# A change to a kernel

A Trainium2 kernel in Tile for eight cores. Each change is traced through the code before it is run; then its result is given, and at the end why.

## The inputs

The reference program's inputs, by name, type and shape, before any split over the cores:

~~~text
x: bfloat16 [2708, 512]
adj: bfloat16 [2708, 2708]
L0_gnn_W: bfloat16 [512, 512]
L0_gnn_b: bfloat16 [512]
L2_gnn_W_sa: bfloat16 [512, 512]
L2_gnn_a_sa: bfloat16 [1, 1024]
L2_gnn_W_gcnb: bfloat16 [512, 512]
L2_gnn_b_gcnb: bfloat16 [512]
L2_gnn_Wa: bfloat16 [1, 1024]
L2_gnn_ba: bfloat16 [1]
L2_gnn_Wb: bfloat16 [1, 1024]
L2_gnn_bb: bfloat16 [1]
L3_gnn_weight: bfloat16 [512, 512]
~~~

## The kernel

This version passes the check below.

~~~python
import math
from concourse import bass, mybir
from concourse.kernels.custom_comms.operand import DstId, remote_transfer
from concourse.libnrt import PhysicalAddress, get_dma_mask_from_physical, logical_to_physical_core_id
BF = mybir.dt.bfloat16
F16 = mybir.dt.float16
F32 = mybir.dt.float32
A = mybir.AluOpType
AF = mybir.ActivationFunctionType
N = 2708
D = 512
NT = 22
OWN = 339
ROWS = [(0, 128), (128, 128), (256, 83)]
PIECES = [(0, 8), (8, 16), (16, 22)]
E_SHIFT = 64.0
def kt(t):
    return 128 if t < 16 else 112 if t < NT - 1 else 100
def k0(t):
    return 128 * t if t < 16 else 2048 + 112 * (t - 16)
def input_shard_spec():
    return {}
def kernel(tc, ins, outs):
    nc = tc.nc
    x, adj, out = ins["x"], ins["adj"], outs[0]
    groups = [list(range(8))]
    from contextlib import ExitStack
    with ExitStack() as es:
        cpool = es.enter_context(tc.sbuf_pool(name="const", bufs=1))
        wk = es.enter_context(tc.sbuf_pool(name="work", bufs=2))
        pp = es.enter_context(tc.psum_pool(name="ps", bufs=8))
        def const(shape, dt, name):
            return cpool.tile(shape, dt, name=name)
        def bank(dt=F32):
            return pp.tile([128, 512 if dt == F32 else 1024], dt, name="bank", tag="bank")
        yg = cpool.tile([128, NT, D], F16, name="yg", tag="yg")
        x1g = cpool.tile([128, NT, D], F16, name="x1g", tag="x1g")
        x2g = const([128, NT, D], F16, "x2g")
        bag = const([128, NT, D], BF, "bag")
        srg = const([128, NT], F32, "srg")
        ces = ExitStack()
        cc = ces.enter_context(
            tc.collective(
                replica_groups=groups,
                shared_outs=[yg[:], x1g[:], x2g[:], bag[:], srg[:]],
                sems=15,
            )
        )
        sem_i = [0]
        E = mybir.EngineType
        es.enter_context(tc.manual_schedule(engines={E.PE, E.DVE, E.Activation, E.Pool, E.SP}))
        def gather(dst, src, p, width):
            nonlocal cc
            sem = cc.sems[sem_i[0]]
            sem_i[0] += 1
            t0, t1 = PIECES[p]
            q, m = (16, 128) if p < 2 else (14, 84)
            d = dst[: 8 * q, t0:t1, :] if width > 1 else dst[: 8 * q, t0:t1]
            pat = "R (c q) f -> S (q R) c f" if width > 1 else "R (c q) f -> S (q R) (c f)"
            inc = cc.remote_dma_broadcast_einops(d, src[:m], remote_sem=sem, repeat=pat, sizes={"q": q})
            cc.wait_inc(sem, inc, acquire=[d])
        warm = const([128, 1], F32, "warm")
        w0n = cpool.tile([128, 4, D], BF, name="w0n", tag="wn")
        nc.scalar.dma_start(out=w0n[:], in_=ins["L0_gnn_W"][:].rearrange("(t p) f -> p t f", p=128))
        pid = nc.sync.partition_id()
        pid = nc.s_assert_within(nc.sync.snap(pid), 0, 7)
        lrow = nc.s_assert_within(nc.sync.snap(pid - (pid // 4) * 4 + 2704), 2704, 2707)
        av = adj[0:2704, :].rearrange("(m r) f -> r m f", r=8)
        xv = x[0:2704, :].rearrange("(m r) f -> r m f", r=8)
        natall = cpool.tile([128, 3, N], BF, name="natall", tag="nat")
        nat = [natall[:, i, :] for i in range(3)]
        xo = [cpool.tile([128, D], BF, name=f"xo{i}", tag=f"xo{i}") for i in range(3)]
        for i, (o, n) in enumerate(ROWS):
            m = min(n, 338 - o)
            if i < 2:
                nc.sync.dma_start(out=xo[i][:m], in_=xv[bass.ds(pid, 1), o : o + m, :])
            if i == 1:
                nc.sync.dma_start(out=xo[2][:82], in_=xv[bass.ds(pid, 1), 256:338, :])
                nc.sync.dma_start(out=xo[2][82:83], in_=x[bass.ds(lrow, 1), :])
            nc.sync.dma_start(out=nat[i][:m], in_=av[bass.ds(pid, 1), o : o + m, :])
            if m < n:
                nc.sync.dma_start(out=nat[i][m:n], in_=adj[bass.ds(lrow, 1), :])
        b0b = const([128, D], BF, "b0b")
        nc.sync.dma_start(out=b0b[:], in_=ins["L0_gnn_b"][:].unsqueeze(0).broadcast_to([128, D]))
        nc.vector.memset(warm[:], 0.0)
        nc.scalar.activation(warm[:], warm[:], AF.Sqrt)
        identb = const([128, 128], BF, "identb")
        nc.gpsimd.memset(identb[:], 0.0)
        nc.gpsimd.affine_select(
            out=identb[:], in_=identb[:], pattern=[[-1, 128]], compare_op=A.not_equal, fill=1.0, base=0,
            channel_multiplier=1,
        )
        identh = const([128, 128], F16, "identh")
        nc.gpsimd.tensor_copy(identh[:], identb[:])
        onesh = const([128, 128], F16, "onesh")
        nc.vector.memset(onesh[:], 1.0)
        ones16 = const([128, 1], F16, "ones16")
        nc.vector.memset(ones16[:], 16.0)
        eps = const([128, 1], F32, "eps")
        nc.vector.memset(eps[:], 1e-5)
        nhalf = const([128, 1], F32, "nhalf")
        nc.gpsimd.memset(nhalf[:], -0.5)
        nc.vector.memset(srg[:], 0.0)
        adjT = const([128, NT, OWN], BF, "adjT")
        nc.vector.memset(adjT[96:128, 16:22, :], 0.0)
        def last_rows(w, rhs, between):
            o, n = ROWS[2]
            sT = wk.tile([128, 4, 83], F16, name="sT", tag="sT", bufs=1)
            def turn(f):
                nc.tensor.transpose(tr[:n, f * 128 : f * 128 + 128], sT[:, f, :], identh[:])
            for f in range(4):
                av = bank()
                for t in range(NT):
                    k = kt(t)
                    nc.tensor.matmul(
                        av[:, :n], rhs[:k, t, f * 128 : f * 128 + 128], w[:k, t, o : o + n],
                        start=t == 0, stop=t == NT - 1,
                    )
                nc.scalar.copy(sT[:, f, :], av[:, :n])
            between()
            tr = bank(F16)
            for f in range(4):
                turn(f)
            return tr
        def zt():
            return wk.tile([128, D], F32, name="z", tag="z", bufs=4)
        def small(name, w=1):
            return wk.tile([128, w], F32, name=name, tag=name, bufs=4)
        def rpow(dst, src):
            nc.gpsimd.tensor_tensor(dst, src, nhalf[: src.shape[0]], A.pow)
        def w3_half(h):
            pb = bank(BF)
            for k in range(2):
                f = 2 * h + k
                for o in range(4):
                    c = k * 512 + o * 128
                    nc.tensor.transpose(pb[:, c : c + 128], w3n[:, o, f * 128 : f * 128 + 128], identb[:])
            return pb
        pbw = bank()
        for _ in range(7):
            nc.tensor.matmul(
                pbw[:], onesh[:], onesh[:].unsqueeze(1).broadcast_to([128, 4, 128]), start=True, stop=True
            )
        w0t = cpool.tile([128, 4, D], BF, name="w0t", tag="wt")
        incT = const([128, NT, OWN], F16, "incT")
        scr = incT[:, 0:8, :].rearrange("p a b -> p (a b)")[:, 0:N]
        rs3 = const([128, 3], F32, "rs3")
        d3 = const([128, 3], F32, "d3")
        c3 = const([128, 3], F32, "c3")
        nc.vector.memset(c3[:], 1.0)
        nc.vector.memset(rs3[:], 1.0)
        dd = [d3[:, i : i + 1] for i in range(3)]
        ys = [cpool.tile([128, D], F16, name=f"ys{i}", tag=f"ys{i}") for i in range(3)]
        nc.vector.memset(ys[2][64:96], 0.0)
        xT = cpool.tile([128, 4, OWN], BF, name="xT", tag="xT")
        act_copy, dve_copy = nc.scalar.copy, nc.vector.tensor_copy
        def nat_transposes(i, a, b, eng):
            o, n = ROWS[i]
            pb = bank(BF)
            for t in range(a, b):
                k = kt(t)
                c = (t - a) * 128
                nc.tensor.transpose(pb[:k, c : c + n], nat[i][:n, k0(t) : k0(t) + k], identb[:n, :n])
            pv = pb[:].rearrange("p (a b) -> p a b", a=8)
            if b < NT:
                eng(adjT[:, a:b, o : o + n], pv[:, : b - a, :n])
            else:
                eng(adjT[:112, a : b - 1, o : o + n], pv[:112, : b - 1 - a, :n])
                eng(adjT[:100, b - 1, o : o + n], pv[:100, b - 1 - a, :n])
        def count(i):
            n = ROWS[i][1]
            nc.vector.tensor_scalar(scr[:n], nat[i][:n], 0.0, 0.0, A.is_gt, A.add, accum_out=c3[:n, i : i + 1])
        def row_sum(i):
            n = ROWS[i][1]
            nc.vector.tensor_scalar(scr[:n], nat[i][:n], 1.0, 1.0, A.mult, A.add, accum_out=rs3[:n, i : i + 1])
            rpow(dd[i][:n], rs3[:n, i : i + 1])
        def x_transposes(i, eng):
            o, n = ROWS[i]
            pb = bank(BF)
            for f in range(4):
                nc.tensor.transpose(pb[:, f * 128 : f * 128 + n], xo[i][:n, f * 128 : f * 128 + 128], identb[:n, :n])
            eng(xT[:, :, o : o + n], pb[:, 0:512].rearrange("p (a b) -> p a b", a=4)[:, :, 0:n])
        yacc = [None] * 3
        def y_matmul(i):
            o, n = ROWS[i]
            yacc[i] = bank()
            for f in range(4):
                nc.tensor.matmul(yacc[i][:n], xT[:, f, o : o + n], w0t[:, f, :], start=f == 0, stop=f == 3)
        def y_out(i):
            n = ROWS[i][1]
            nc.scalar.activation(ys[i][:n], yacc[i][:n], AF.Identity, scale=dd[i][:n])
            gather(yg, ys[i], i, D)
        for h, eng in ((0, act_copy), (1, dve_copy)):
            pb = bank(BF)
            for k in range(2):
                f = 2 * h + k
                for o in range(4):
                    c = k * 512 + o * 128
                    nc.tensor.transpose(pb[:, c : c + 128], w0n[:, o, f * 128 : f * 128 + 128], identb[:])
            eng(w0t[:, 2 * h : 2 * h + 2, :], pb[:].rearrange("p (a b) -> p a b", a=2))
        x_transposes(0, act_copy)
        y_matmul(0)
        row_sum(0)
        x_transposes(1, act_copy)
        x_transposes(2, act_copy)
        y_out(0)
        nat_transposes(0, 0, 8, act_copy)
        row_sum(1)
        nat_transposes(0, 8, 16, dve_copy)
        y_matmul(1)
        nat_transposes(0, 16, 22, act_copy)
        y_out(1)
        nat_transposes(1, 0, 8, dve_copy)
        y_matmul(2)
        row_sum(2)
        nat_transposes(1, 8, 16, act_copy)
        nat_transposes(1, 16, 22, dve_copy)
        y_out(2)
        acc0 = [bank() for _ in range(2)] + [None]
        def rows_t(acc, w, rhs, i, ts):
            o, n = ROWS[i]
            for t in ts:
                k = kt(t)
                nc.tensor.matmul(acc[:n], w[:k, t, o : o + n], rhs[:k, t, :], start=t == 0, stop=t == NT - 1)
        def part_rows(acc, w, rhs, i, p):
            rows_t(acc, w, rhs, i, range(*PIECES[p]))
        part_rows(acc0[0], adjT, yg, 0, 0)
        nat_transposes(2, 0, 8, act_copy)
        count(0)
        count(1)
        nat_transposes(2, 8, 16, dve_copy)
        nat_transposes(2, 16, 22, act_copy)
        part_rows(acc0[1], adjT, yg, 1, 0)
        junk = const([1, 8], F16, "junk")
        nc.sync.dma_start(out=junk[:], in_=ys[2][0:1, 0:8])
        alb = const([128, 2, D], BF, "alb")
        nc.sync.dma_start(
            out=alb[:],
            in_=ins["L2_gnn_a_sa"][:].rearrange("a (k f) -> a k f", k=2).broadcast_to([128, 2, D]),
        )
        wsa = const([128, 4, D], BF, "wsa")
        nc.sync.dma_start(out=wsa[:], in_=ins["L2_gnn_W_sa"][:].rearrange("(t p) f -> p t f", p=128))
        wg = const([128, 4, D], BF, "wg")
        nc.sync.dma_start(out=wg[:], in_=ins["L2_gnn_W_gcnb"][:].rearrange("(t p) f -> p t f", p=128))
        w3n = cpool.tile([128, 4, D], BF, name="w3n", tag="wn")
        nc.sync.dma_start(out=w3n[:], in_=ins["L3_gnn_weight"][:].rearrange("(t p) f -> p t f", p=128))
        wab1 = const([128, 4, 2], BF, "wab1")
        wab2 = const([128, 2, D], BF, "wab2")
        bab = const([128, 2], BF, "bab")
        bgb = const([128, D], BF, "bgb")
        nc.sync.dma_start(out=bgb[:], in_=ins["L2_gnn_b_gcnb"][:].unsqueeze(0).broadcast_to([128, D]))
        for k, (w, b) in enumerate([("L2_gnn_Wa", "L2_gnn_ba"), ("L2_gnn_Wb", "L2_gnn_bb")]):
            with nc.allow_non_contiguous_dma(reason="small weight column"):
                nc.sync.dma_start(
                    out=wab1[:, :, k], in_=ins[w][0, 0:D].rearrange("(t p) -> p t", p=128)
                )
            nc.sync.dma_start(out=wab2[:, k, :], in_=ins[w][:, D : 2 * D].broadcast_to([128, D]))
            nc.sync.dma_start(out=bab[:, k : k + 1], in_=ins[b][:].unsqueeze(0).broadcast_to([128, 1]))
        def stats(z, n):
            st = small("st", 6)
            mv = small("mv", 2)
            nc.vector.bn_stats(st[:n], z[:n])
            nc.vector.bn_aggr(mv[:n], st[:n])
            return mv
        def std_of(mv, n):
            sd = small("sd")
            nc.scalar.activation(sd[:n], mv[:n, 1:2], AF.Sqrt, bias=eps[:n])
            return sd
        def rstd_of(mv, n):
            ve = small("ve")
            rs = small("rs")
            nc.vector.tensor_scalar(ve[:n], mv[:n, 1:2], 1e-5, None, A.add)
            rpow(rs[:n], ve[:n])
            return rs
        part_rows(acc0[0], adjT, yg, 0, 1)
        rows_t(acc0[0], adjT, yg, 0, range(16, 19))
        h3 = const([128, 3], F32, "h3")
        id3 = const([128, 3], F32, "id3")
        ideg = [id3[:, i : i + 1] for i in range(3)]
        hb = const([128, OWN], F16, "hb")
        pre = [cpool.tile([128, D], F32, name=f"pre{i}", tag=f"pre{i}") for i in range(3)]
        def pre_row(i):
            n = ROWS[i][1]
            nc.gpsimd.tensor_tensor(pre[i][:n], xo[i][:n], b0b[:n], A.add)
        def pre_row2(i):
            n = ROWS[i][1]
            dy = zt()
            nc.scalar.activation(dy[:n], ys[i][:n], AF.Identity, scale=dd[i][:n])
            nc.gpsimd.tensor_tensor(pre[i][:n], pre[i][:n], dy[:n], A.add)
        def inc_mask(a, b):
            s = (slice(None), slice(a, b), slice(None))
            nc.vector.tensor_scalar(incT[s], adjT[s], 0.0, None, A.is_gt)
        def inc_mul(a, b):
            s = (slice(None), slice(a, b), slice(None))
            nc.vector.tensor_tensor(
                incT[s], incT[s], hb[:].unsqueeze(1).broadcast_to([128, b - a, OWN]), A.mult
            )
        def inc_add(a, b, eng=nc.vector):
            s = (slice(None), slice(a, b), slice(None))
            eng.tensor_tensor(incT[s], incT[s], adjT[s], A.add)
        count(2)
        for i in range(3):
            pre_row(i)
        pre_row2(0)
        cm = const([128, 3], F32, "cm")
        nc.vector.tensor_scalar(cm[:], c3[:], 1e-24, None, A.max)
        nc.gpsimd.tensor_tensor(h3[:], cm[:], nhalf[:].broadcast_to([128, 3]), A.pow)
        pre_row2(1)
        pre_row2(2)
        inc_mask(0, 8)
        hc = const([128, 3], F32, "hc")
        nc.vector.tensor_scalar(hc[:], h3[:], 60000.0, None, A.min)
        pbh = bank()
        for i, (o, n) in enumerate(ROWS):
            dg = wk.tile([128, 128], F16, name="dgh", tag="dgh", bufs=8)
            nc.vector.tensor_scalar(dg[:n, :n], identb[:n, :n], hc[:n, i : i + 1], None, A.mult)
            nc.tensor.matmul(pbh[:, o : o + n], onesh[:n, :], dg[:n, :n], start=True, stop=True)
        rows_t(acc0[0], adjT, yg, 0, range(19, 22))
        nc.scalar.copy(hb[:], pbh[:, :OWN])
        inc_mask(8, 22)
        x1 = [cpool.tile([128, D], F16, name=f"x1_{i}", tag=f"x1_{i}") for i in range(3)]
        nc.gpsimd.memset(x1[2][64:96], 0.0)
        vcol = const([128, 4, 2], F32, "vcol")
        vb = const([128, 2, D], F16, "vb")
        def v_product(j):
            k, f = 1 - j // 4, j % 4
            pr = wk.tile([128, D], F32, name="vprod", tag="vprod", bufs=2)
            nc.gpsimd.tensor_tensor(pr[:], wsa[:, f, :], alb[:, k, :], A.mult)
            nc.scalar.activation(pr[:], pr[:], AF.Copy, accum_out=vcol[:, f, k : k + 1])
        def l0_end(i, fill, vs=()):
            n = ROWS[i][1]
            z = zt()
            nc.vector.scalar_tensor_tensor(z[:n], acc0[i][:n, :D], dd[i][:n], pre[i][:n], A.mult, A.add)
            mv = stats(z, n)
            sd = std_of(mv, n)
            for v in vs:
                v_product(v)
            fill()
            rs = small("rs")
            nc.vector.reciprocal(rs[:n], sd[:n])
            nc.vector.tensor_scalar(x1[i][:n], z[:n], mv[:n, 0:1], rs[:n], A.subtract, A.mult)
            gather(x1g, x1[i], i, D)
        inc_mul(0, 4)
        v_product(0)
        l0_end(0, lambda: inc_mul(4, 7), (1, 2))
        inc_mul(7, 8)
        inc_add(0, 4)
        part_rows(acc0[1], adjT, yg, 1, 1)
        part_rows(acc0[1], adjT, yg, 1, 2)
        v_product(3)
        l0_end(1, lambda: inc_add(4, 7), (4, 5))
        inc_add(7, 8)
        inc_mul(8, 16)
        for t in range(12, 16):
            inc_add(t, t + 1, nc.gpsimd)
        acc1 = [bank() for _ in range(2)] + [None]
        acc0[2] = last_rows(adjT, yg, lambda: rows_t(acc1[0], incT, x1g, 0, range(0, 4)))
        rows_t(acc1[0], incT, x1g, 0, range(4, 8))
        part_rows(acc1[1], incT, x1g, 1, 0)
        vdiag = {}
        def v_diag(k):
            for f in range(4):
                dg = wk.tile([128, 128], F16, name="dgh", tag="dgh", bufs=8)
                nc.gpsimd.tensor_tensor(dg[:], identb[:], vcol[:, f, k : k + 1].broadcast_to([128, 128]), A.mult)
                vdiag[k, f] = dg
        l0_end(2, lambda: inc_add(8, 12))
        part_rows(acc1[0], incT, x1g, 0, 1)
        rows_t(acc1[1], incT, x1g, 1, range(8, 12))
        v_product(6)
        v_product(7)
        inc_mul(16, 22)
        inc_add(16, 22)
        v_diag(1)
        v_diag(0)
        dg1 = const([128, 3], F32, "dg1")
        nc.vector.tensor_tensor(dg1[:], c3[:], h3[:], A.mult)
        nc.vector.scalar_tensor_tensor(dg1[:], rs3[:], -1.0, dg1[:], A.add, A.add)
        nc.vector.reciprocal(id3[:], dg1[:])
        scr2 = const([128, D], F16, "scr2")
        x2 = [const([128, D], F16, f"x2_{i}") for i in range(3)]
        sl = [const([128, 1], F32, f"sl{i}") for i in range(3)]
        sr = [const([128, 1], F32, f"sr{i}") for i in range(3)]
        nc.gpsimd.memset(x2[2][64:96], 0.0)
        nc.gpsimd.memset(sr[2][64:96], 0.0)
        slb = const([128, OWN], F16, "slb")
        cl = const([128, 3], F32, "cl")
        nc.gpsimd.memset(cl[:], 1.0)
        xd = [const([128, 2], F32, f"xd{i}") for i in range(3)]
        def dot(i, row, dst):
            n = ROWS[i][1]
            nc.vector.scalar_tensor_tensor(scr2[:n], x2[i][:n], 1.0, row[:n], A.mult, A.mult, accum_out=dst)
        diag = {}
        def sl_slow(i):
            n = ROWS[i][1]
            pr = wk.tile([128, D], F32, name="vprod", tag="vprod", bufs=2)
            nc.gpsimd.tensor_tensor(pr[:n], x2[i][:n], vb[:n, 0, :], A.mult)
            nc.scalar.activation(pr[:n], pr[:n], AF.Copy, accum_out=sl[i][:n])
        def sl_diag(i, eng):
            n = ROWS[i][1]
            dg = wk.tile([128, 128], F16, name="dgs", tag="dgs", bufs=3)
            eng.tensor_tensor(dg[:n, :n], identb[:n, :n], sl[i][:n].broadcast_to([n, n]), A.mult)
            diag[i] = dg
        def sr_dot(i):
            n = ROWS[i][1]
            dot(i, vb[:, 1, :], sr[i][:n])
        def l1_end(i, fill=None):
            n = ROWS[i][1]
            z = zt()
            nc.vector.scalar_tensor_tensor(z[:n], acc1[i][:n, :D], ideg[i][:n], x1[i][:n], A.mult, A.add)
            mv = stats(z, n)
            sd = std_of(mv, n)
            if fill:
                fill()
            rs = small("rs")
            nc.vector.reciprocal(rs[:n], sd[:n])
            nc.vector.tensor_scalar(x2[i][:n], z[:n], mv[:n, 0:1], rs[:n], A.subtract, A.mult)
            gather(x2g, x2[i], i, D)
        def l1_xd(i, k):
            n = ROWS[i][1]
            xdr = small("xdr")
            dot(i, wab2[:, k, :], xdr[:n])
            nc.vector.tensor_scalar(xd[i][:n, k : k + 1], xdr[:n], bab[:n, k : k + 1], 0.5, A.add, A.mult)
        mnz = cpool.tile([128, NT, OWN], F16, name="mnz", tag="nat")
        def mnz_part(a, b):
            nc.vector.tensor_scalar(mnz[:, a:b, :], adjT[:, a:b, :], 0.0, None, A.not_equal)
        mnz_part(0, 22)
        part_rows(acc1[0], incT, x1g, 0, 2)
        rows_t(acc1[1], incT, x1g, 1, range(12, 16))
        for k in (1, 0):
            pb = bank()
            for f in range(4):
                nc.tensor.matmul(pb[:, f * 128 : f * 128 + 128], onesh[:], vdiag[k, f][:], start=True, stop=True)
            nc.scalar.copy(vb[:, k, :], pb[:])
        l1_end(0)
        part_rows(acc1[1], incT, x1g, 1, 2)
        l1_end(1, lambda: sr_dot(0))
        gather(srg, sr[0], 0, 1)
        gacc = [bank() for _ in range(4)]
        GT = cpool.tile([128, 4, OWN], F16, name="GT", tag="GT")
        def g_part(f, p):
            g_t(f, range(*PIECES[p]))
        def g_t(f, ts):
            for t in ts:
                k = kt(t)
                nc.tensor.matmul(
                    gacc[f][:, :OWN], x2g[:k, t, f * 128 : f * 128 + 128], adjT[:k, t, :],
                    start=t == 0, stop=t == NT - 1,
                )
        acc1[2] = last_rows(incT, x1g, lambda: g_t(0, range(0, 3)))
        g_t(0, range(3, 8))
        for f in range(1, 3):
            g_part(f, 0)
        g_t(3, range(0, 4))
        sl_slow(0)
        def fill2():
            sl_slow(1)
            sr_dot(1)
        l1_end(2, fill2)
        dot(2, vb[:, 0, :], sl[2][:83])
        sl_diag(2, nc.vector)
        sl_diag(0, nc.gpsimd)
        sl_diag(1, nc.gpsimd)
        gather(srg, sr[1], 1, 1)
        sr_dot(2)
        gather(srg, sr[2], 2, 1)
        nc.scalar.activation(warm[:], warm[:], AF.Exp)
        pbs = bank()
        def sl_row(i):
            o, n = ROWS[i]
            nc.tensor.matmul(pbs[:, o : o + n], onesh[:n, :], diag[i][:n, :n], start=True, stop=True)
        for i in range(3):
            sl_row(i)
        nc.scalar.copy(slb[:], pbs[:, :OWN])
        g_t(3, range(4, 8))
        eT = incT
        srs = const([128, NT], F32, "srs")
        es2 = const([128, 2, OWN], F32, "es2")
        def e_shift(p):
            a, b = PIECES[p]
            nc.vector.tensor_scalar(srs[:, a:b], srg[:, a:b], -0.01, math.log(E_SHIFT), A.mult, A.add)
        def e_pair(t0):
            k = kt(t0)
            for t in (t0, t0 + 1):
                u = wk.tile([128, OWN], F16, name="u", tag="u", bufs=6)
                nc.vector.tensor_scalar(u[:k], slb[:k], srg[:k, t : t + 1], 0.0, A.add, A.max)
                nc.scalar.activation(eT[:k, t, :], u[:k], AF.Exp, bias=srs[:k, t : t + 1], scale=-0.99)
        def e_mask(t0):
            k = kt(t0)
            s = (slice(0, k), slice(t0, t0 + 2), slice(None))
            nc.vector.tensor_tensor(eT[s], eT[s], mnz[s], A.mult)
            if t0 == 0:
                nc.gpsimd.tensor_copy(es2[:], eT[s])
            else:
                nc.gpsimd.tensor_tensor(es2[:k], es2[:k], eT[s], A.add)
        def gt_out(f):
            nc.vector.tensor_copy(GT[:, f, :], gacc[f][:, :OWN])
        e_shift(0)
        e_pair(0)
        e_pair(2)
        e_mask(0)
        e_pair(4)
        e_mask(2)
        e_pair(6)
        e_mask(4)
        for f in range(4):
            g_part(f, 1)
        e_shift(1)
        e_pair(8)
        e_mask(6)
        e_pair(10)
        e_mask(8)
        e_pair(12)
        e_mask(10)
        e_pair(14)
        for f in range(4):
            g_part(f, 2)
        e_shift(2)
        gt_out(0)
        e_pair(16)
        gt_out(1)
        e_pair(18)
        e_mask(12)
        gt_out(2)
        gt_out(3)
        e_pair(20)
        e_mask(14)
        e_mask(16)
        e_mask(18)
        e_mask(20)
        bwt = cpool.tile([128, 4, D], BF, name="bwt", tag="wt")
        tb = [cpool.tile([128, D], F32, name=f"tb{i}", tag=f"pre{i}") for i in range(3)]
        aa = const([128, 2, 3], F32, "aa")
        ET = cpool.tile([128, 4, OWN], F16, name="ET", tag="xT")
        x3 = [cpool.tile([128, D], F16, name=f"x3_{i}", tag=f"ys{i}") for i in range(3)]
        bas = [cpool.tile([128, D], BF, name=f"bas{i}", tag=f"x1_{i}") for i in range(3)]
        nc.gpsimd.memset(bas[2][64:96], 0.0)
        xb = [None] * 3
        pbb = bank()
        def l2_b(i):
            o, n = ROWS[i]
            xb[i] = bank()
            for f in range(4):
                nc.tensor.matmul(xb[i][:n], GT[:, f, o : o + n], wg[:, f, :], start=f == 0, stop=f == 3)
            for f in range(4):
                nc.tensor.matmul(
                    pbb[:n, 2 * i : 2 * i + 2], GT[:, f, o : o + n], wab1[:, f, :], start=f == 0, stop=f == 3
                )
            nc.scalar.copy(tb[i][:n], xb[i][:n])
        def l2_gates():
            nc.vector.memset(aa[:], 0.0)
            for i in range(3):
                n = ROWS[i][1]
                for k in range(2):
                    nc.scalar.activation(
                        aa[:n, k, i : i + 1], pbb[:n, 2 * i + k : 2 * i + k + 1], AF.Tanh,
                        bias=xd[i][:n, k : k + 1], scale=0.5,
                    )
            nc.vector.tensor_scalar(aa[:], aa[:], 0.5, 0.5, A.mult, A.add)
        def l2_bias():
            for i in range(3):
                n = ROWS[i][1]
                bga = zt()
                nc.scalar.activation(bga[:n], bgb[:n], AF.Identity, scale=aa[:n, 1, i : i + 1])
                nc.vector.scalar_tensor_tensor(tb[i][:n], tb[i][:n], aa[:n, 1, i : i + 1], bga[:n], A.mult, A.add)
        for i in range(3):
            l2_b(i)
        eshb = wk.tile([128, 1024], F16, name="esh", tag="vprod", bufs=2)
        esh = eshb[:, 0 : 2 * OWN].rearrange("p (a b) -> p a b", a=2)
        s3 = const([128, 3], F32, "s3")
        nc.gpsimd.memset(s3[:], 1.0)
        def e_sums():
            esb = bank()
            for i, (o, n) in enumerate(ROWS):
                for h in range(2):
                    nc.tensor.matmul(
                        esb[:n, i : i + 1], esh[:, h, o : o + n], ones16[:], start=h == 0, stop=h == 1
                    )
            nc.vector.tensor_tensor(s3[:, 0:2], esb[:, 0:2], cl[:, 0:2], A.mult)
            nc.vector.tensor_tensor(s3[:83, 2:3], esb[:83, 2:3], cl[:83, 2:3], A.mult)
            nc.vector.tensor_scalar(s3[:], s3[:], 1e-5 * E_SHIFT, None, A.add)
            nc.vector.reciprocal(s3[:], s3[:])
            nc.vector.tensor_tensor(s3[:], s3[:], cl[:], A.mult)
            nc.vector.tensor_tensor(s3[:], s3[:], aa[:, 0, :], A.mult)
        def e_rows(i, hooks):
            o, n = ROWS[i]
            for f in range(4):
                acc = bank()
                for t in range(NT):
                    k = kt(t)
                    nc.tensor.matmul(
                        acc[:, :n], x2g[:k, t, f * 128 : f * 128 + 128], eT[:k, t, o : o + n],
                        start=t == 0, stop=t == NT - 1,
                    )
                nc.scalar.copy(ET[:, f, o : o + n], acc[:, :n])
                hook = hooks.get((i, f))
                if hook:
                    hook()
        vv = [None] * 3
        xa = [None] * 3
        zz = [None] * 3
        def l2_mm(i):
            o, n = ROWS[i]
            xa[i] = bank()
            for f in range(4):
                nc.tensor.matmul(xa[i][:n], ET[:, f, o : o + n], wsa[:, f, :], start=f == 0, stop=f == 3)
        def l2_v(i):
            n = ROWS[i][1]
            vv[i] = zt()
            nc.vector.scalar_tensor_tensor(vv[i][:n], xa[i][:n], s3[:n, i : i + 1], tb[i][:n], A.mult, A.add)
            nc.scalar.activation(vv[i][:n], vv[i][:n], AF.Tanh, scale=0.5)
        def l2_end(i):
            o, n = ROWS[i]
            z = vv[i]
            nc.vector.scalar_tensor_tensor(z[:n], z[:n], 0.5, x2[i][:n], A.mult, A.add)
            mv = stats(z, n)
            nc.vector.tensor_scalar(bas[i][:n], z[:n], mv[:n, 0:1], None, A.is_gt)
            gather(bag, bas[i], i, D)
            zz[i] = (z, mv)
        def l2_norm(i):
            n = ROWS[i][1]
            z, mv = zz[i]
            rs = rstd_of(mv, n)
            nc.vector.tensor_scalar(x3[i][:n], z[:n], mv[:n, 0:1], rs[:n], A.subtract, A.mult)
        def e_first():
            for i in range(3):
                for k in range(2):
                    l1_xd(i, k)
        def e_gates():
            for i in range(3):
                m = ROWS[i][1]
                nc.scalar.activation(cl[:m, i : i + 1], sl[i][:m], AF.Exp, scale=-0.01)
            l2_gates()
            nc.vector.tensor_scalar(esh, es2[:], 0.0625, None, A.mult)
        def e_out(i):
            l2_v(i)
            l2_end(i)
        hooks = {
            (0, 0): e_first, (0, 2): e_gates, (0, 3): l2_bias, (1, 0): e_sums, (1, 1): lambda: e_out(0),
            (2, 0): lambda: e_out(1),
        }
        e_rows(0, hooks)
        l2_mm(0)
        e_rows(1, hooks)
        wtr = [w3_half(0)]
        l2_mm(1)
        e_rows(2, hooks)
        wtr.append(w3_half(1))
        l2_mm(2)
        e_out(2)
        for h in range(2):
            nc.scalar.activation(bwt[:, 2 * h : 2 * h + 2, :], wtr[h][:].rearrange("p (a b) -> p a b", a=2), AF.Sign)
        for i in range(3):
            l2_norm(i)
        nc.scalar.activation(warm[:], warm[:], AF.Sqrt)
        ces.close()
        outa = cpool.tile([128, NT, D], BF, name="outa", tag="yg")
        outb = cpool.tile([128, NT, D], BF, name="outb", tag="x1g")
        nc.vector.memset(outa[:, 0:8, :], 0.0)
        nc.vector.memset(outa[:, 8:16, :], 0.0)
        nc.gpsimd.memset(outb[:, 0:8, :], 0.0)
        og = [outa[:, 0:8, :], outa[:, 8:16, :], outb[:, 0:8, :]]
        cc = es.enter_context(
            tc.collective(replica_groups=groups, shared_outs=[outa[:], outb[:]], sems=3, stream="out")
        )
        def send_rows(i, src):
            n = ROWS[i][1]
            for arm in tc.SwitchCoreId([E.Pool], n=256):
                rank = arm.logical % 8
                base = arm.logical - rank
                phys = [logical_to_physical_core_id(base + r, arm.node_id_4, trn_type="TRN2") for r in range(8)]
                assert phys[rank] == arm.pa.phys
                masks = [get_dma_mask_from_physical(p, phys[0]) for p in phys]
                pa = PhysicalAddress.from_phys(phys[0])
                cc.remote_dma_fused(
                    [
                        remote_transfer(
                            dst_ids=[DstId(rid=pa.rid, pnc=pa.pnc)],
                            dma_engine_mask=masks[rank],
                            remote_sem=cc.sems[i].sem,
                            src=src[:n],
                            dst=og[i][:n, rank, :],
                        )
                    ]
                )
                if rank == 0:
                    cc.wait_inc(cc.sems[i], sum(bin(m).count("1") for m in masks), acquire=[og[i][:n]])
        BT = cpool.tile([128, 4, OWN], F16, name="BT", tag="GT")
        accs = {}
        def l3_part(i, pieces):
            for f in range(4):
                l3_f(i, f, pieces)
        def l3_f(i, f, pieces):
                o, n = ROWS[i]
                if (i, f) not in accs:
                    accs[i, f] = bank()
                acc = accs[i, f]
                for p in pieces:
                    for t in range(*PIECES[p]):
                        k = kt(t)
                        nc.tensor.matmul(
                            acc[:, :n], bag[:k, t, f * 128 : f * 128 + 128], adjT[:k, t, o : o + n],
                            start=t == 0, stop=t == NT - 1,
                        )
                if 2 in pieces:
                    nc.scalar.copy(BT[:, f, o : o + n], acc[:, :n])
        def l3_end(i):
            o, n = ROWS[i]
            z = zt()
            nh = 2 if i == 2 else 1
            w = D // nh
            st = wk.tile([128, 2, 6], F32, name="st2", tag="st2", bufs=2)
            mv = small("mv", 2)
            for h in range(nh):
                ps = bank()
                c = slice(w * h, w * h + w)
                for f in range(4):
                    nc.tensor.matmul(ps[:n, :w], BT[:, f, o : o + n], bwt[:, f, c], start=f == 0, stop=f == 3)
                nc.vector.scalar_tensor_tensor(z[:n, c], ps[:n, :w], 0.0, x3[i][:n, c], A.max, A.add)
                nc.vector.bn_stats(st[:n, h, :], z[:n, c])
            nc.vector.bn_aggr(mv[:n], st[:n, :nh, :])
            sd = std_of(mv, n)
            rs = small("rs")
            nc.vector.reciprocal(rs[:n], sd[:n])
            zo = cpool.tile([128, D], BF, name=f"zo{i}", tag=f"xo{i}")
            nc.vector.tensor_scalar(zo[:n], z[:n], mv[:n, 0:1], rs[:n], A.subtract, A.mult)
            send_rows(i, zo)
            m = min(n, 338 - o)
            nc.sync.dma_start(
                out=out[8 * o : 8 * (o + m), :].rearrange("(p r) f -> p r f", r=8), in_=og[i][:m]
            )
            if m < n:
                nc.scalar.dma_start(out=out[8 * (o + m) : N, :].unsqueeze(0), in_=og[i][m:n, 0:4, :])
        l3_part(0, [0])
        l3_part(0, [1])
        l3_part(1, [0])
        l3_part(0, [2])
        l3_f(1, 0, [1, 2])
        l3_end(0)
        for f in range(1, 4):
            l3_f(1, f, [1, 2])
        l3_f(2, 0, [0, 1])
        l3_end(1)
        l3_f(2, 0, [2])
        for f in range(1, 4):
            l3_f(2, f, [0, 1, 2])
        l3_end(2)
~~~

## The check

Each version is built for the chip and then run in the instruction-level simulator with its race detector on. The run must end, and the outputs must be finite and agree with the reference within bounds. A version can fail by a data race, a semaphore race, a deadlock, NaN or inf, wrong values, a read of memory that it has not written, or a refusal by the build. The simulator fills memory that was never written with NaN and refuses most reads of bytes that still belong to an earlier tile. Tile gives a tile its slot at its first write; tiles of one tag take their slots in the order in which the code first writes them, while other ready work may be reordered; a deadlock over slots is found when the kernel is built. The race detector takes semaphore waits and drains, with what follows from them, as order. Queue order serves between TensorE's matmuls and transposes, except in the row-tile case below; on another engine it does not order a compute instruction's write after an earlier compute instruction's read, whatever the distance. It also counts as data races, when nothing orders them, two engines on one PSUM bank and 32-partition quadrant, reads included; two matmuls from different row tiles of one tiling mode into one bank and quadrant; and two Pool instructions in which different Q7 cores both read or both write the same 16 partitions, the cores being counted from each operand's start partition. A wait on an engine's compute instruction covers its earlier compute instructions. Most reads of SBUF or PSUM bytes last written under another tensor's name are refused, padding included.

## Change 1, to the kernel above

~~~diff
--- before.py
+++ after.py
@@ -80,8 +80,6 @@
             nc.sync.dma_start(out=nat[i][:m], in_=av[bass.ds(pid, 1), o : o + m, :])
             if m < n:
                 nc.sync.dma_start(out=nat[i][m:n], in_=adj[bass.ds(lrow, 1), :])
-        b0b = const([128, D], BF, "b0b")
-        nc.sync.dma_start(out=b0b[:], in_=ins["L0_gnn_b"][:].unsqueeze(0).broadcast_to([128, D]))
         nc.vector.memset(warm[:], 0.0)
         nc.scalar.activation(warm[:], warm[:], AF.Sqrt)
         identb = const([128, 128], BF, "identb")
@@ -102,7 +100,7 @@
         nc.gpsimd.memset(nhalf[:], -0.5)
         nc.vector.memset(srg[:], 0.0)
         adjT = const([128, NT, OWN], BF, "adjT")
-        nc.vector.memset(adjT[96:128, 16:22, :], 0.0)
+        nc.gpsimd.memset(adjT[96:128, 16:22, :], 0.0)
         def last_rows(w, rhs, between):
             o, n = ROWS[2]
             sT = wk.tile([128, 4, 83], F16, name="sT", tag="sT", bufs=1)
@@ -151,7 +149,7 @@
         nc.vector.memset(rs3[:], 1.0)
         dd = [d3[:, i : i + 1] for i in range(3)]
         ys = [cpool.tile([128, D], F16, name=f"ys{i}", tag=f"ys{i}") for i in range(3)]
-        nc.vector.memset(ys[2][64:96], 0.0)
+        nc.gpsimd.memset(ys[2][64:96], 0.0)
         xT = cpool.tile([128, 4, OWN], BF, name="xT", tag="xT")
         act_copy, dve_copy = nc.scalar.copy, nc.vector.tensor_copy
         def nat_transposes(i, a, b, eng):
@@ -170,9 +168,17 @@
         def count(i):
             n = ROWS[i][1]
             nc.vector.tensor_scalar(scr[:n], nat[i][:n], 0.0, 0.0, A.is_gt, A.add, accum_out=c3[:n, i : i + 1])
+        rsa = const([128, 1], F32, "rsa")
         def row_sum(i):
             n = ROWS[i][1]
-            nc.vector.tensor_scalar(scr[:n], nat[i][:n], 1.0, 1.0, A.mult, A.add, accum_out=rs3[:n, i : i + 1])
+            h = 1120 if i == 0 else 0
+            if h:
+                nc.scalar.activation(scr[:n, :h], nat[i][:n, :h], AF.Copy, accum_out=rsa[:n])
+            nc.vector.tensor_scalar(
+                scr[:n, h:], nat[i][:n, h:], 1.0, 1.0, A.mult, A.add, accum_out=rs3[:n, i : i + 1]
+            )
+            if h:
+                nc.vector.tensor_tensor(rs3[:n, i : i + 1], rs3[:n, i : i + 1], rsa[:n], A.add)
             rpow(dd[i][:n], rs3[:n, i : i + 1])
         def x_transposes(i, eng):
             o, n = ROWS[i]
@@ -190,7 +196,7 @@
             n = ROWS[i][1]
             nc.scalar.activation(ys[i][:n], yacc[i][:n], AF.Identity, scale=dd[i][:n])
             gather(yg, ys[i], i, D)
-        for h, eng in ((0, act_copy), (1, dve_copy)):
+        for h, eng in ((0, dve_copy), (1, dve_copy)):
             pb = bank(BF)
             for k in range(2):
                 f = 2 * h + k
@@ -201,9 +207,13 @@
         x_transposes(0, act_copy)
         y_matmul(0)
         row_sum(0)
-        x_transposes(1, act_copy)
-        x_transposes(2, act_copy)
+        x_transposes(1, dve_copy)
+        x_transposes(2, dve_copy)
         y_out(0)
+        b0b = const([128, D], BF, "b0b")
+        junk = const([1, 16], F16, "junk")
+        nc.sync.dma_start(out=junk[:, 0:8], in_=ys[0][0:1, 0:8])
+        nc.sync.dma_start(out=b0b[:], in_=ins["L0_gnn_b"][:].unsqueeze(0).broadcast_to([128, D]))
         nat_transposes(0, 0, 8, act_copy)
         row_sum(1)
         nat_transposes(0, 8, 16, dve_copy)
@@ -231,8 +241,7 @@
         nat_transposes(2, 8, 16, dve_copy)
         nat_transposes(2, 16, 22, act_copy)
         part_rows(acc0[1], adjT, yg, 1, 0)
-        junk = const([1, 8], F16, "junk")
-        nc.sync.dma_start(out=junk[:], in_=ys[2][0:1, 0:8])
+        nc.sync.dma_start(out=junk[:, 8:16], in_=ys[2][0:1, 0:8])
         alb = const([128, 2, D], BF, "alb")
         nc.sync.dma_start(
             out=alb[:],
@@ -655,9 +664,6 @@
         ces.close()
         outa = cpool.tile([128, NT, D], BF, name="outa", tag="yg")
         outb = cpool.tile([128, NT, D], BF, name="outb", tag="x1g")
-        nc.vector.memset(outa[:, 0:8, :], 0.0)
-        nc.vector.memset(outa[:, 8:16, :], 0.0)
-        nc.gpsimd.memset(outb[:, 0:8, :], 0.0)
         og = [outa[:, 0:8, :], outa[:, 8:16, :], outb[:, 0:8, :]]
         cc = es.enter_context(
             tc.collective(replica_groups=groups, shared_outs=[outa[:], outb[:]], sems=3, stream="out")
@@ -706,13 +712,14 @@
         def l3_end(i):
             o, n = ROWS[i]
             z = zt()
-            nh = 2 if i == 2 else 1
-            w = D // nh
-            st = wk.tile([128, 2, 6], F32, name="st2", tag="st2", bufs=2)
+            cuts = [0, 128, 320, 512] if i == 2 else [0, 512]
+            nh = len(cuts) - 1
+            st = wk.tile([128, 3, 6], F32, name="st2", tag="st2", bufs=2)
             mv = small("mv", 2)
             for h in range(nh):
                 ps = bank()
-                c = slice(w * h, w * h + w)
+                c = slice(cuts[h], cuts[h + 1])
+                w = cuts[h + 1] - cuts[h]
                 for f in range(4):
                     nc.tensor.matmul(ps[:n, :w], BT[:, f, o : o + n], bwt[:, f, c], start=f == 0, stop=f == 3)
                 nc.vector.scalar_tensor_tensor(z[:n, c], ps[:n, :w], 0.0, x3[i][:n, c], A.max, A.add)
~~~

### Trace

1. The diff, hunk by hunk.
 - `b0b` and its SP load leave the head of the SP queue.
 - `adjT[96:128, 16:22, :]` memset: DVE to Pool.
 - `ys[2][64:96]` memset: DVE to Pool.
 - `row_sum`: new tile `rsa` [128,1] F32. For i = 0, columns 0..1119 of `nat[0]` are summed on ScalarE and 1120..2707 on VectorE, then added.
 - First `w0t` copy and `x_transposes(1)`, `(2)`: ACT to DVE.
 - `b0b` and a wider `junk` [1,16] are placed after `y_out(0)`; a second junk DMA fills columns 8:16.
 - Three memsets of `outa`/`outb` (tags `yg`, `x1g`) are removed.
 - `l3_end(2)`: three column cuts 0/128/320/512 in place of two; `st` becomes [128,3,6].

2. `b0b` move. SP meets `nc.sync.dma_start(out=junk[:, 0:8], in_=ys[0][0:1, 0:8])`, which needs ScalarE's write of `ys[0]` in `y_out(0)`. Could SP block something that `y_out(0)` needs? `y_out(0)` needs `xo[0]`, `w0n` and `nat[0]`. `w0n` is issued on the scalar queue, and the others are issued on SP earlier in code. No cycle. `b0b` is first read in `pre_row(0)`, printed much later, under the same name. The two junk writes are disjoint columns (0:8, 8:16), both F16 to F16, and nothing reads `junk`. Closed.

3. Pool memset of `adjT[96:128, 16:22, :]`. The operand is BF in SBUF, legal for Pool. Later writers of those bytes are `nat_transposes(i, 16, 22, ...)` on ACT or DVE, e.g. `eng(adjT[:112, a : b - 1, ...])`, which overlap rows 96..111 and so wait across engines. Does another Pool instruction write or read these bytes? Pool reads `adjT` only in `inc_add(t, t + 1, nc.gpsimd)` for t = 12..15, outside 16:22. No Pool pair shares the bytes.

4. Pool memset of `ys[2][64:96]`. `y_out(2)` has ScalarE write rows 0..82, overlapping 64..82, so that write waits on the memset. Row 83, sent by `src[:m]` with m = 84 for piece 2, still has the memset as its writer. `pre_row2(2)` reads `ys[2][:83]` on ScalarE. No second Pool compute access exists before the tag is reused by `x3`. Closed.

5. `row_sum(0)`. `scr` is a flat view of `incT[:, 0:8]`, 2712 columns cut to 2708. ScalarE writes `scr[:128, 0:1120]` and VectorE writes `scr[:128, 1120:2708]`; these are disjoint. `row_sum(1)` overwrites all of `scr` on DVE, overlapping ScalarE's earlier write, a cross-engine hazard that Tile orders by semaphore.
 Is the self-loop counted once? In `dg1`, `rs3` is followed by `-1.0`, so the accumulator holds 1 plus the sum. The DVE half gives 1 + sum(1120..2707), `rsa` gives sum(0..1119), and the added result is 1 + the full sum. For i = 1, 2, `h` is 0 and `scr[:n, 0:]` is the old instruction. `rsa[:128]` is written by `accum_out` before the `tensor_tensor` that reads it. `rpow` on Pool reads after the add. The values hold.

6. Engine swaps. `w0t` and `xT` copies read PSUM and write BF SBUF, legal on DVE. Could DVE wait on itself through the queue? DVE order is both `w0t` copies, the DVE part of `row_sum(0)`, its add, `x_transposes(1)`, `(2)`, `row_sum(1)`. The add waits for ScalarE's `rsa`; ScalarE at that point has only `x_transposes(0)`'s copy before it, which depends on PE transposes of `xo[0]`. Nothing there waits on a later DVE instruction. Closed.

7. `l3_end(2)`. Widths are 128, 192, 192, summing to 512. Each cut takes a bank and reads at most 192 fp32 columns, inside one 2 KiB bank. `st[:n, h, :]` for h = 0..2 fits [128,3,6], and `bn_aggr` reads `st[:n, :3, :]`, all written; for i = 0, 1 only `[:, :1]`. The cuts are now unequal, so the combination must weight by count; the six-value statistics include that only if `bn_aggr` uses the counts, and the Trainium skill does not say. A slight doubt remains. Bank turnover: by the third cut the first banks' readers are earlier DVE work, and the `accs` banks of row group 2 have their ScalarE copies before, so there is no cycle.

8. Removed memsets. They covered `outa[:, 0:8]`, `outa[:, 8:16]` and `outb[:, 0:8]`, exactly `og[0]`, `og[1]`, `og[2]`. Who else writes these bytes, on each core? In `send_rows`, every arm computes `pa = PhysicalAddress.from_phys(phys[0])` and sends with `dst=og[i][:n, rank, :]` to the single destination `dst_ids=[DstId(rid=pa.rid, pnc=pa.pnc)]`. All eight transfers land in rank 0's memory.
 On rank 0, rank values 0..7 fill all eight blocks of `og[i][:n]`, and `if rank == 0: cc.wait_inc(...)` waits for them. So rank 0's own reads are covered: i = 0 and 1 need 128 rows, and i = 2 needs `og[2][:82]` plus row 82, blocks 0:4, within the 83 rows sent.

9. Who reads them on ranks 1..7? After `send_rows(i, zo)` the code runs `nc.sync.dma_start(out=out[8 * o : 8 * (o + m), :]..., in_=og[i][:m])`. This line is outside `for arm in tc.SwitchCoreId(...)` and outside `if rank == 0`. Every core therefore issues it, e.g. rank 3 reads `outa[0:128, 0:8, :]`.
 On rank 3 no transfer arrives in `outa`, as its own transfer goes to rank 0. Before the change, `nc.vector.memset(outa[:, 0:8, :], 0.0)` was the writer of those bytes on rank 3. After it, none is printed.

10. What do the bytes hold there? `outa` has `tag="yg"` in the pool with `bufs=1`, so it takes the slot of `yg`, both [128, 22, 512] with 2-byte elements. `yg` was filled on every core by `gather(yg, ys[i], i, D)`, a broadcast. Hence block 0..7 of `outa` on rank 3 still carries `yg`'s piece 0 bytes, under `yg`'s name. `outb[:, 0:8]` likewise carries `x1g`.
 Could `tc.collective(shared_outs=[outa[:], outb[:]])` count as a write that hands over the bytes? The first collective lists `yg`, `x1g`, `x2g` and `bag` without a memset, but those are fully received on each core before being read, so they show only that a slot can be had, not that the contents pass. No printed line writes data on ranks 1..7. `acquire=[og[i][:n]]` stands in the rank 0 arm only.

11. Weighing. The moves to Pool, the split row sum, the SP reorder and the engine swaps close; unequal statistics chunks leave a minor doubt about values. The removed memsets leave ranks 1..7 executing `in_=og[0][:128]` over bytes last written as `yg`. This read takes place on every schedule and is met at `l3_end(0)`, before any output comparison. The forecast is a refused read of another tile's data; the remaining chance is that the collective itself hands over the bytes or that the other ranks' reads are not checked.

Verdict before the run: it reads memory that it has not written, or goes out of bounds (chance of passing: 17 in 100).

### Result

The version read memory that it had not written, or went out of bounds.

~~~text
concourse.bass_interp.WorkerFailure: Worker process crashed during simulation: 2 (exit code 1), 3 (exit code 1), 4 (exit code 1), 5 (exit code 1), 6 (exit code 1), 7 (exit code 1), 8 (exit code 1)
Worker 2 raised RuntimeError: Attempt to read data for sbuf tensor outa_1573 (id: 196) accessed memory that's potentially conflicting with
- yg_103 (line 36, id: 6)
(The other workers' errors are in this exception's `raised`, and on stderr.)
~~~

## Trying a fix

Steps 9 and 10 found it: the reader `outa_1573` (id 196) meets bytes of `yg_103` (line 36, id 6). Workers 2 to 8 are likely ranks 1 to 7. `og[1]` and, over `x1g`, `og[2]` share the slip; each needs a local write on every core.

~~~diff
--- before.py
+++ after.py
@@ -665,4 +665,7 @@
         outa = cpool.tile([128, NT, D], BF, name="outa", tag="yg")
         outb = cpool.tile([128, NT, D], BF, name="outb", tag="x1g")
+        nc.vector.memset(outa[:, 0:8, :], 0.0)
+        nc.vector.memset(outa[:, 8:16, :], 0.0)
+        nc.gpsimd.memset(outb[:, 0:8, :], 0.0)
         og = [outa[:, 0:8, :], outa[:, 8:16, :], outb[:, 0:8, :]]
         cc = es.enter_context(
~~~

The three memsets give `og[0]`, `og[1]` and `og[2]` a writer under their own names on every core, in the place that the passing version had them, and they add no space. The other hunks stay. The first fault may have hidden a later one in `l3_end(2)`, where chunks of 128, 192 and 192 columns need statistics weighted by count. The split row sum also changes rounding slightly. Both risks look small. Chance of passing: 90 in 100.

The patched version passed the check.

The run confirms that the three memsets give ranks 1 to 7 defined bytes; it was not run on a chip. The patch cures the fault and gives up the memset removal. "On every core" asks too much: on rank 0 the sends fill all that is read. The `nc.scalar.dma_start` of the last rows reads `og[2]` on every core too, and the patch covers it. No run tested another hunk alone.

## Why change 1 failed

The deciding rule comes from the check's text: most reads of bytes last written under another tensor's name are refused. When a tile takes over a tag's slot, most reads of its bytes on a core need a write of those bytes under its own name on that core, local or received. Before the change, the memsets of `outa` and `outb` protected the output DMAs on the seven cores that receive no rows.

On a chip (not run) ranks 1 to 7 of the failing version would copy stale gathered bits into their own `out`, while rank 0's rows are all sent and waited for.

The trace in hindsight. Steps 8 to 10 decided it, and they hold. One statement is false, without effect on the verdict: step 6 says that ScalarE has only `x_transposes(0)`'s copy before the split sum, but the `w0n` load and `nc.scalar.activation(warm[:], warm[:], AF.Sqrt)` are printed earlier on that engine. The latter waits only on an earlier DVE memset, so the step's conclusion stands.

Step 10 left open whether `shared_outs` hands the bytes over; the message settles that it does not. Step 7 doubted whether `bn_aggr` weights unequal cuts by their counts. The patched version leaves those cuts unchanged and agrees with the reference within bounds, which settles it for the simulator within those bounds.

To carry over. When a memset of a tile that reuses another's tag is removed, check on each core which write fills it under its new name; sends to one rank leave the other ranks' unconditional reads without a writer.
